# A change to a kernel

A Trainium2 kernel in raw Bass. Each change is traced through the code before it is run; then its result is given, and at the end why.

## The inputs

The reference program's inputs, by name, type and shape:

~~~text
L0_attn_x: float32 [8, 512, 512]
L0_attn_Wq: float32 [512, 2048]
L0_attn_Wk: float32 [512, 2048]
L0_attn_Wv: float32 [512, 2048]
L0_attn_Wg: float32 [512, 48]
L0_attn_Wo: float32 [2048, 512]
L0_ffn_W_r: float32 [512, 1]
L0_ffn_b_r: float32 [1]
L0_ffn_W1: float32 [512, 2048]
L0_ffn_b1: float32 [2048]
L0_ffn_W2: float32 [2048, 512]
L0_ffn_b2: float32 [512]
L0_ffn_position_ids: int32 [4, 1024]
L0_ffn_cache_position: int32 [1024]
~~~

## The kernel

This version passes the check below. Parts that the changes do not touch are left out, as marked.

~~~python
import numpy as np
import concourse.bass as bass
from concourse import mybir
from concourse.alu_op_type import AluOpType as ALU
B, N, D = 8, 512, 512
H, HD = 16, 128
BS = 64
NB = N // BS
WIN = 64
DFF = 4 * 512
# ... lines 11 to 16 stand in the diff
FT = DFF // P
EARLY = 6
BASE = 10000.0
F32, F32R, BF16 = mybir.dt.float32, mybir.dt.float32r, mybir.dt.bfloat16
ACT = mybir.ActivationFunctionType
# ... lines 22 to 27 left out
def consts():
    half = HD // 2
    inv = (np.float32(1.0) / np.float32(BASE) ** (np.arange(half, dtype=np.float32) / np.float32(half))).astype(np.float32)
    th = (np.arange(N, dtype=np.float32)[:, None] * inv[None, :]).astype(np.float32)
    cos, sin = np.cos(th).T.astype(np.float32), np.sin(th).T.astype(np.float32)
    cosk = np.concatenate([cos, cos])
    sink = np.concatenate([-sin, sin])
    rope = np.stack([cosk, sink], 1)
    p = np.arange(P)
    ident = np.eye(P)
    causal = np.where(p[None, :] <= p[:, None], 0.0, -NEG)
    c = np.arange(P + WIN)
    window = np.where((c[None, :] <= p[:, None] + WIN) & (c[None, :] >= p[:, None]), 0.0, -NEG)
    q = p[:, None] + P * np.arange(T)[None, :]
    ends = (np.arange(NB) + 1) * BS - 1
    cmask = np.where(q[:, :, None] >= ends, 0.0, NEG)
    some = (q >= ends[0]) / BS
    before = np.where(p[:, None] < p[None, :], 1.0, 0.0)
# ... lines 46 to 52 stand in the diff
for _n, _w in (("ident", P), ("window", P + WIN), ("cmask", T * NB), ("some", T)):
    MISC[_n] = (_at, _at + _w)
    _at += _w
MISCW = _at
class Region:
    def __init__(self, nc, at):
        self.nc, self.at = nc, at
    def __call__(self, name, shape, dt=F32):
# ... lines 61 to 63 left out
        t = self.nc.alloc_sbuf_tensor_at(name, shape, dt, offset=self.at)
        self.at += -(-n // 32) * 32
        return t
def f32(ap):
    return ap.bitcast(F32)
def build(nc, x, wq, wk, wv, wg, wo, wr, br, w1, b1, w2, b2, rope_d, misc_d, late_d, out):
# ... lines 70 to 76 left out
    banks = [nc.alloc_psum_tensor(f"bank{i}", [P, 512], F32) for i in range(8)]
    o_dram = nc.dram_tensor("o_scratch", [H * B, P, N], F32, kind="Internal").ap()
    def m(name):
        a, b = MISC[name]
        return misc[:, a:b]
# ... lines 82 to 87 left out
    chunks = Chunks(nc, Region(nc, xt_at), wo, o_dram)
    attend(nc, phase, banks, m, gates, gates_full, xt_hi, xt_lo, weights, rope_d, misc_d, o_dram, gates_dram, chunks)
    project_and_route(nc, xt_at, chunks, banks, m, late_d, x, wr, br, w1, b1, w2, b2, out)
class Weights:
    def __init__(self, nc, r, wq, wk, wv):
        self.nc = nc
        self.at = r.at
# ... lines 95 to 105 left out
    def load(self, sp, p, k, s):
        sp.dma_start(self.raw[k][s][:], self.dram[k][:, :, bass.ds(p * (2 * HD) + s * HD, HD)]).then_inc(self.loaded[k][s], 16)
    def load_v(self, sp, p):
        if not (isinstance(p, int) and p == 0):
            sp.wait_ge(self.v_split, p * 2)
        sp.dma_start(self.v_raw[:], self.dram[2][:, :, bass.ds(p * (2 * HD), 2 * HD)]).then_inc(self.v_loaded, 16)
    def high(self, act, p, k, s):
        act.wait_ge(self.loaded[k][s], p * 16 + 16)
        self.nc.scalar.activation(self.hi[k][s][:], self.raw[k][s][:], ACT.Copy).then_inc(self.split[k][s], 1)
    def high_v(self, act, p):
        act.wait_ge(self.v_loaded, p * 16 + 16)
        self.nc.scalar.activation(self.v_hi[:], self.v_raw[:], ACT.Copy).then_inc(self.v_split, 1)
    def low(self, eng, ops, p, k, s):
        eng.wait_ge(self.split[k][s], p * 2 + 1)
        ops.tensor_tensor(self.lo[k][s][:], self.raw[k][s][:], f32(self.hi[k][s][:]), ALU.subtract).then_inc(self.split[k][s], 1)
    def low_v(self, eng, ops, p):
        eng.wait_ge(self.v_split, p * 2 + 1)
        ops.tensor_tensor(self.v_lo[:], self.v_raw[:], f32(self.v_hi[:]), ALU.subtract).then_inc(self.v_split, 1)
def normalise(nc, phase, banks, misc, m, gates, xt_hi, xt_lo, x, wg, misc_d, weights):
# ... lines 125 to 137 left out
    S = nc.alloc_semaphore
# ... lines 139 to 148 left out
    with nc.Block() as block:
# ... lines 150 to 165 left out
        def _(pool):
            g = nc.gpsimd
            def refine(i):
                pool.wait_ge(inverted, i + 1)
                g.tensor_tensor(yy[:, i], y[:, i], y[:, i], ALU.mult).then_inc(newton, 1)
                pool.wait_ge(newton, i * NN + 1)
                g.tensor_tensor(yy[:, i], yy[:, i], ve[:, i], ALU.mult).then_inc(newton, 1)
                pool.wait_ge(newton, i * NN + 2)
                g.tensor_scalar(yy[:, i], yy[:, i], -0.5, 1.5, ALU.mult, ALU.add).then_inc(newton, 1)
                pool.wait_ge(newton, i * NN + 3)
                g.tensor_tensor(y[:, i], yy[:, i], y[:, i], ALU.mult).then_inc(newton, 1)
                pool.wait_ge(newton, i * NN + 4)
                g.tensor_scalar(minus[:, i], y[:, i], -1.0, None, ALU.mult).then_inc(newton, 1)
                pool.wait_ge(newton, i * NN + 5)
                g.tensor_tensor(minus[:, i], minus[:, i], mv[:, i, :, 0], ALU.mult).then_inc(newton, 1)
# ... lines 181 to 184 left out
            g.tensor_tensor(wg_lo[:], wg_raw, f32(wg_hi[:]), ALU.subtract).then_inc(wg_split, 1)
# ... lines 186 to 191 left out
        def _(dve):
            v = nc.vector
            def measure(i):
# ... lines 195 to 204 left out
                v.tensor_scalar(ve[:, i], mv[:, i, :, 1], EPS, None, ALU.add).then_inc(ve_ready, 1)
# ... lines 206 to 208 left out
            def low(i):
                for c in range(C):
                    dve.wait_ge(xt_hi_ready, i * C + c + 1)
                    v.tensor_tensor(xt_lo[:, i, c, :], xbank(i, c)[:, :], f32(xt_hi[:, i, c, :]), ALU.subtract).then_inc(xt_lo_ready, 1)
# ... lines 213 to 224 left out
        def _(act):
# ... lines 226 to 233 left out
            def high(i):
                for c in range(C):
                    act.wait_ge(xt_transposed, i * C + c + 1)
                    nc.scalar.activation(xt_hi[:, i, c, :], xbank(i, c)[:, :], ACT.Copy).then_inc(xt_hi_ready, 1)
            def copy_gates(i):
# ... lines 239 to 241 left out
                nc.scalar.activation(ge[i % 2][:], banks[6][:, :], ACT.Copy).then_inc(g_copied, 1)
            def place_gates(i):
                act.wait_ge(g_turned, i + 1)
                turned = banks[7][:, :].rearrange("p (t q) -> p t q", t=T)[:, :, 0:3 * H].rearrange("p t (r g s) -> p s t r g", r=3, s=2)
                for s in range(2):
                    nc.scalar.activation(gates_v[:, i, s], turned[:, s], ACT.Copy).then_inc(g_placed, 1)
# ... lines 248 to 251 left out
            nc.scalar.activation(wg_hi[:], wg_raw, ACT.Copy).then_inc(wg_split, 1)
# ... lines 253 to 276 left out
                        last = nc.tensor.transpose(xbank(i, c)[:, t * P:(t + 1) * P], xin[i % NX][:, t, c * P:(c + 1) * P], m("ident"))
# ... lines 278 to 292 left out
                    last = nc.tensor.transpose(banks[7][:, t * P:(t + 1) * P], ge[i % 2][:, t * P:(t + 1) * P], m("ident"))
# ... lines 294 to 305 left out
def attend(nc, phase, banks, m, gates, gates_full, xt_hi, xt_lo, weights, rope_d, misc_d, o_dram, gates_dram, chunks):
# ... lines 307 to 330 left out
    S = nc.alloc_semaphore
# ... lines 332 to 374 left out
    with nc.Block() as block:
        @block.sync
        def _(sp):
# ... lines 378 to 381 left out
            def store(p, k, j):
                u = unit(p, k, j)
                if j < 3:
                    p, k = (p, k - 1) if not (isinstance(k, int) and k == 0) else (p - 1, 3)
                    j += 4
                j -= 3
                sp.wait_ge(out_evacuated, u - 1)
                sp.dma_start(o_dram[bass.ds(p * PAIR + k * 2 + (j % 2) * B + j // 2, 1)].rearrange("o p n -> p (o n)"), o_sb[:])\
                    .then_inc(out_slot_free, 16)
# ... lines 391 to 397 left out
            def body(p, k, j, project=True, output=True, gate=False, ahead=False, split=False):
                u = unit(p, k, j)
                if output:
                    store(p, k, j)
                if project:
                    swap(u, 0)
                if gate:
                    load_gates(p)
                if split is not False:
                    sp.wait_ge(projected[0], split * PAIR - 1 + j % 2)
                    weights.load(sp, split, 0, j % 2)
                if project:
                    if output:
                        sp.wait_ge(out_slot_free, (u - 2) * 16 + 16)
                    swap(u, 1)
                if split is not False:
                    sp.wait_ge(projected[1], split * PAIR - 1 + j % 2)
                    weights.load(sp, split, 1, j % 2)
                if ahead is not False:
                    weights.load_v(sp, ahead)
# ... lines 418 to 451 left out
        def _(pool):
# ... lines 453 to 460 left out
            def low(u, k):
                pool.wait_ge(hi_done[k], u + 1)
                nc.gpsimd.tensor_tensor(qk_lo[k][:], s_full[k][:], f32(qk_hi[k][:]), ALU.subtract).then_inc(lo_done[k], 1)
            def body(p, k, j, split=False):
                u = unit(p, k, j)
                turn(u, 0)
                turn(u, 1)
                low(u, 0)
                low(u, 1)
                if split is not False:
                    if j % 2:
                        weights.low_v(pool, nc.gpsimd, split)
                    weights.low(pool, nc.gpsimd, split, 1, j % 2)
# ... lines 474 to 490 left out
        def _(pe):
# ... lines 492 to 499 left out
            def project_values(b, s):
                for i in range(2):
                    out = banks[7][:, :].rearrange("p (a i d) -> p i a d", a=2, i=2)[:, i]
                    at = (2 * s + i) * P
# ... lines 504 to 510 left out
            def body(p, k, j, project=True, score=True, end=True):
                u = unit(p, k, j)
                begun = isinstance(u, int) and u == 0
# ... lines 514 to 536 left out
                if end:
# ... lines 538 to 540 left out
                    for g, js in enumerate(((0,), (1,), (2, 3))):
                        if project and g:
                            pe.wait_ge(evacuated[2 - g], u + 1)
                        at = 0
# ... lines 545 to 555 left out
                if end:
# ... lines 557 to 559 left out
                    for i in range(T):
# ... lines 561 to 564 left out
                        slot = value_slot((j - 2) % 4, i)
# ... lines 566 to 585 left out
        def _(act):
# ... lines 587 to 592 left out
            def high(u, k):
# ... lines 594 to 596 left out
                nc.scalar.activation(qk_hi[k][:], s_full[k][:], ACT.Copy).then_inc(hi_done[k], 1)
            def pt_high(u, g):
                w = (512, 384, 384)[g]
                act.wait_ge(pt_ready, (u - 2) * 3 + g + 1)
                nc.scalar.activation(pt_hi[:, PTOFF[g]:PTOFF[g] + w], banks[PT_BANK[g]][:, 0:w], ACT.Copy).then_inc(pt_hi_done, 1)
# ... lines 602 to 611 left out
            def output_out(u):
                act.wait_ge(out_ready, u - 2)
                act.wait_ge(out_slot_free, (u - 3) * 16 + 16)
                nc.scalar.activation(o_sb[:], banks[6][:, :], ACT.Copy).then_inc(out_evacuated, 1)
# ... lines 616 to 621 left out
            def values_high(u, j):
                act.wait_ge(projected[2], u)
                a, b = value_slots((j - 1) % 4)
                nc.scalar.activation(v_hi[:, a:b + 1:b - a].rearrange("p a i d -> p a (i d)"),
                                     banks[7][:, :].rearrange("p (a n) -> p a n", a=2), ACT.Copy).then_inc(v_hi_done, 1)
            def body(p, k, j, project=True, score=True, end=True, values=True, output=True, split=False):
                u = unit(p, k, j)
                if output:
                    output_out(u)
                if project:
                    evacuate(u, 0)
                if end:
                    mix_far(u - 2, 2)
                    mix_far(u - 2, 1)
                if values:
                    values_high(u, j)
                if project:
                    evacuate(u, 1)
                if end:
                    for g in range(3):
                        pt_high(u, g)
                if score:
                    exp_of_row(u, 3)
                    exp_of_window(u, 3)
                if project:
                    high(u, 0)
                if split is not False:
                    weights.high(act, split, 0, j % 2)
                if score:
                    exp_of_row(u, 2)
                    exp_of_window(u, 2)
                    exp_of_row(u, 1)
                    exp_of_window(u, 1)
                    act.wait_ge(cmp_step, (u - 1) * NC + 3)
                    nc.scalar.activation(sc, sc, ACT.Exp).then_inc(exp_cmp, 1)
                    exp_of_row(u, 0)
                    exp_of_window(u, 0)
                if project:
                    high(u, 1)
                if split is not False:
                    if j % 2:
                        act.wait_ge(projected[2], split * PAIR)
                        weights.high_v(act, split)
                    weights.high(act, split, 1, j % 2)
# ... lines 666 to 688 left out
        def _(dve):
            def read(v, t):
# ... lines 691 to 695 left out
                nc.vector.tensor_tensor_reduce(out=win[:, t, lo:], in0=n[:, k0:k1], in1=m("window")[:, lo:], scale=1.0, scalar=3e38,
                                               op0=ALU.add, op1=ALU.min, accum_out=shift2[:, t:t + 1]).then_inc(win_masked, 1)
                nc.vector.reduce_sum(sc[:, t, 0:nb], n[:, 0:nb * BS].rearrange("p (n s) -> p n s", s=BS), AX.X).then_inc(row_read, 1)
            def mask(v, t):
                block = banks[t][:, t * P:(t + 1) * P]
                dve.wait_ge(scores_ready, v * T + scored_at[t])
                nc.vector.tensor_tensor(block, block, causal[:], ALU.add).then_inc(causal_masked, 1)
            def pt_low(u, g):
                w = (512, 384, 384)[g]
                dve.wait_ge(pt_hi_done, (u - 2) * 3 + g + 1)
                nc.vector.tensor_tensor(pt_lo[:, PTOFF[g]:PTOFF[g] + w], banks[PT_BANK[g]][:, 0:w],
                                        f32(pt_hi[:, PTOFF[g]:PTOFF[g] + w]), ALU.subtract).then_inc(pt_lo_done, 1)
            def mix(t, part, to):
                b0, b1 = part
# ... lines 710 to 721 left out
            def mix_window(v, t):
                lo, k0, k1 = near(t)
                dve.wait_ge(near_mixed, v * T + mixed_at[t])
                nc.vector.scalar_tensor_tensor(out=probs[:, E1OFF[t] + k0:E1OFF[t] + k1], in0=win[:, t, lo:], scalar=coef[:, 2, t:t + 1],
                                               in1=banks[t][:, k0:k1], op0=ALU.mult, op1=ALU.add).then_inc(probs_ready, 1)
            def values_low(u, j):
                a, b = value_slots(j)
                dve.wait_ge(v_hi_done, u + 1)
                nc.vector.tensor_tensor(v_lo[:, a:b + 1:b - a].rearrange("p a i d -> p a (i d)"),
                                        banks[7][:, :].rearrange("p (a n) -> p a n", a=2),
                                        f32(v_hi[:, a:b + 1:b - a]).rearrange("p a i d -> p a (i d)"), ALU.subtract).then_inc(v_lo_done, 1)
            def body(p, k, j, project=True, score=True, end=True, split=False):
# ... lines 734 to 743 left out
                if score:
# ... lines 745 to 749 left out
                    nc.vector.scalar_tensor_tensor(out=sc, in0=sc, scalar=-1.0 / BS,
                                                   in1=m("cmask").rearrange("p (t n) -> p t n", n=NB),
                                                   op0=ALU.mult, op1=ALU.add).then_inc(cmp_step, 1)
# ... lines 753 to 755 left out
                    nc.vector.tensor_tensor(sc, sc, mc[:].rearrange("p (t o) -> p t o", o=1).to_broadcast([P, T, NB]),
                                            ALU.subtract).then_inc(cmp_step, 1)
# ... lines 758 to 764 left out
                    nc.vector.tensor_tensor(coef[:, 0:2], rc[:, 0:2], gate[:, 0:2], ALU.mult).then_inc(cmp_step, 1)
                    dve.wait_ge(cmp_step, v * NC + 6)
                    nc.vector.tensor_tensor(cb[:], sc, coef[:, 0, :].rearrange("p (t o) -> p t o", o=1).to_broadcast([P, T, NB]),
                                            ALU.mult).then_inc(cmp_step, 1)
# ... lines 769 to 773 left out
                    nc.vector.tensor_tensor(coef[:, 2], rc[:, 2], gate[:, 2], ALU.mult).then_inc(win_step, 1)
# ... lines 775 to 798 left out
            nc.vector.tensor_tensor(gc, gc, m("some").rearrange("p (a t) -> p a t", a=1).to_broadcast([P, U, T]),
                                    ALU.mult).then_inc(zeros_set, 1)
# ... lines 801 to 815 left out
class Chunks:
    def __init__(self, nc, r, wo, o_dram):
# ... lines 818 to 833 left out
        S = nc.alloc_semaphore
# ... lines 835 to 844 left out
    def high_first(self, act, k):
        act.wait_ge(self.raw_loaded[0], k * 16 + 16)
        self.nc.scalar.activation(self.wo_hi[:, k * self.G:(k + 1) * self.G, :], self.o_raw[0][:], ACT.Copy).then_inc(self.wo_hi_split, 1)
# ... lines 848 to 850 left out
        self.nc.scalar.activation(self.o_hi[k % 2][:], self.o_raw[1][:], ACT.Copy).then_inc(self.hi_split, 1)
    def low_wo(self, dve, k):
        dve.wait_ge(self.wo_hi_split, k + 1)
        self.nc.vector.tensor_tensor(self.wo_lo[:, k * self.G:(k + 1) * self.G, :], self.o_raw[0][:],
                                     f32(self.wo_hi[:, k * self.G:(k + 1) * self.G, :]), ALU.subtract).then_inc(self.wo_lo_split, 1)
    def low(self, pool, b, k, slot):
        pool.wait_ge(self.hi_split, b * self.K + k + 1)
        self.nc.gpsimd.tensor_tensor(self.o_lo[k % 2][:], self.o_raw[slot][:], f32(self.o_hi[k % 2][:]),
                                     ALU.subtract).then_inc(self.lo_split, 1)
def project_and_route(nc, at, chunks, banks, m, late_d, x, wr, br, w1, b1, w2, b2, out):
# ... lines 861 to 869 stand in the diff
    wo_lo_split = chunks.wo_lo_split
    xin = r("xin2", [P, T, D])
# ... lines 872 to 879 stand in the diff
    br_all = r("br_all", [P, 1])
    b2_all = r("b2_all", [P, D])
    stats, mv = r("stats2", [P, T, 6]), r("mv2", [P, T, 2])
    ve, sd, y, yy = (r(f"{k}_2", [P, T]) for k in ("ve", "sd", "y", "yy"))
    wraw, wcol, count, sel, unsel, selcum, slot_sb = (r(k, [P, T]) for k in ("wraw", "wcol", "count", "sel", "unsel", "selcum", "slot_sb"))
    wsel = r("wsel", [P, T])
    assert r.at <= nc.sbuf_usable_end, r.at
    S = nc.alloc_semaphore
    small_loaded = S("small_loaded")
# ... lines 889 to 900 stand in the diff
    def wait_used(eng):
        eng.wait_ge(chunk_used, B * K + 2)
    def wait_raw_free(eng):
        eng.wait_ge(lo_split, B * K - 1)
# ... lines 905 to 912 stand in the diff
        def _(sp):
            def load_o(b, k):
                sp.wait_ge(lo_split, b * K + k - 1)
                sp.dma_start(o_raw[k % 2][:], o_v[:, k * G:(k + 1) * G, bass.ds(b, 1), :].rearrange("p g o n -> p (g o) n"))\
                    .then_inc(raw_loaded[k % 2], 16)
            def load_x(b):
                sp.wait_ge(x1_ready, b * T + 1)
                sp.dma_start(xin[:], x[bass.ds(b, 1)].rearrange("o (t p) d -> p (o t) d", p=P)).then_inc(x_loaded, 16)
            def body(b, more):
                if more:
                    for k in range(1, K):
                        load_o(b + 1, k)
                        if k == 1:
                            load_x(b + 1)
                    if more != "next":
                        load_o(b + 2, 0)
                else:
# ... lines 930 to 936 stand in the diff
                    sp.dma_start(wr_all[:], wr.rearrange("d o -> o d").to_broadcast([P, D])).then_inc(small_loaded, 16)
                    sp.dma_start(late[:], late_d).then_inc(small_loaded, 16)
                    sp.dma_start(b2_all[:], b2.rearrange("(o d) -> o d", o=1).to_broadcast([P, D])).then_inc(small_loaded, 16)
                    sp.dma_start(br_all[:], br.rearrange("(o d) -> o d", o=1).to_broadcast([P, 1])).then_inc(small_loaded, 16)
# ... lines 941 to 947 left out
        def _(act):
            def high(b, k):
                act.wait_ge(raw_loaded[k % 2], b * 32 + (k // 2) * 16 + 48)
                act.wait_ge(chunk_used, b * K + k + 1)
                nc.scalar.activation(o_hi[k % 2][:], o_raw[k % 2][:], ACT.Copy).then_inc(hi_split, 1)
            def body(b, more):
                if more:
                    high(b + 1, 1)
                else:
                    first(0)
                act.wait_ge(step, b * NS + 9)
                nc.scalar.activation(sd[:], ve[:], ACT.Sqrt).then_inc(sd_ready, 1)
                if more:
                    high(b + 1, 2)
                    high(b + 1, 3)
                    if more == "next":
                        first(-1)
                    else:
                        high(b + 2, 0)
                else:
                    for f in range(1, EARLY):
                        first(f)
# ... lines 970 to 977 stand in the diff
            high(1, 0)
            batches(act, body)
            rest()
        @block.gpsimd
        def _(pool):
# ... lines 983 to 985 left out
            nc.gpsimd.memset(ve[:], 0.0).then_inc(base_stored, 16)
            for k in range(1, K):
                chunks.low(pool, 0, k, 1)
            with pool.Fori(0, B - 1) as b:
                for k in range(K):
                    chunks.low(pool, b + 1, k, k % 2)
# ... lines 992 to 996 left out
        def _(pe):
# ... lines 998 to 1015 left out
            def body(b, more):
                if more:
                    chunk(b + 1, 0)
                    chunk(b + 1, 1)
                else:
                    pe.wait_ge(x1_ready, B * T + 1)
                    first(0)
                    first(1)
                    first(2)
                pe.wait_ge(diag_ready, b * T + T)
                nc.tensor.matmul(banks[4 if more else 6][:, :], ones, diag[:], start=True, stop=True).then_inc(row_ready, 1)
                if more:
                    chunk(b + 1, 2)
                else:
                    first(3)
                    first(4)
                pe.wait_ge(sel_ready, b + 1)
                nc.tensor.matmul(banks[5 if more else 6][:, 0:T], before, sel[:], start=True, stop=False)
                nc.tensor.matmul(banks[5 if more else 6][:, 0:T], ones, selcum[:], start=False, stop=True).then_inc(slot_ready, 1)
                if more:
                    chunk(b + 1, 3, rows=range(0, T // 2))
                else:
                    first(5)
                pe.wait_ge(onehot_ready, b * T + T)
                for c in range(C):
                    for t in range(T):
                        last = nc.tensor.matmul(banks[6][:, c * P:(c + 1) * P], z2[:, t, c * P:(c + 1) * P], onehot[:, t, :],
# ... lines 1043 to 1050 stand in the diff
                chunk(0, k, first=True)
            first, rest = ex_tensor(pe)
            batches(pe, body)
            rest()
        @block.vector
        def _(dve):
            v = nc.vector
            def body(b, more):
                at = [0]
                def after():
                    dve.wait_ge(step, b * NS + at[0])
                def did(ins):
                    ins.then_inc(step, 1)
                    at[0] += 1
                dve.wait_ge(x_loaded, b * 16 + 16)
                dve.wait_ge(base_stored, b * 16 + 16)
                for t in range(T):
# ... lines 1068 to 1071 left out
                    v.tensor_tensor(x1[:, t], xin[:, t], banks[t][:, :], ALU.add).then_inc(x1_ready, 1)
# ... lines 1073 to 1088 left out
                did(v.tensor_tensor(yy[:], yy[:], ve[:], ALU.mult))
                after()
                did(v.tensor_scalar(yy[:], yy[:], -0.5, 1.5, ALU.mult, ALU.add))
                after()
                did(v.tensor_tensor(y[:], yy[:], y[:], ALU.mult))
                after()
                for t in range(T):
                    v.tensor_scalar(z2[:, t], x1[:, t], mv[:, t, 0:1], y[:, t:t + 1], ALU.subtract, ALU.mult).then_inc(z2_ready, 1)
                if not more:
                    first(1)
                dve.wait_ge(small_loaded, 64)
                for t in range(T):
                    dve.wait_ge(z2_ready, b * T + t + 1)
                    after()
                    did(v.tensor_tensor_reduce(out=junk[:], in0=z2[:, t], in1=wr_all[:], scale=1.0, scalar=0.0,
# ... lines 1104 to 1110 stand in the diff
                if not more:
                    first(2)
                dve.wait_ge(row_ready, b + 1)
                for t in range(T):
                    after()
                    did(v.tensor_scalar(junk[:], banks[4 if more else 6][:, :], wcol[:, t:t + 1], None, ALU.is_ge, ALU.add,
                                        accum_out=count[:, t:t + 1]))
                after()
                did(v.tensor_scalar(sel[:], count[:], float(KTOP), None, ALU.is_lt))
                after()
                did(v.tensor_copy(selcum[:, 1:2], sel[:, 0:1]))
                v.tensor_tensor(wsel[:], wcol[:], sel[:], ALU.mult)
                v.tensor_scalar(unsel[:], sel[:], -1.0, 1.0, ALU.mult, ALU.add).then_inc(step, 1)
                at[0] += 1
# ... lines 1125 to 1127 left out
                v.tensor_tensor(selcum[:, 3:4], selcum[:, 2:3], sel[:, 2:3], ALU.add).then_inc(sel_ready, 1)
                if not more:
                    first(3)
                for t in range(T):
                    v.scalar_tensor_tensor(out=x1[:, t], in0=z2[:, t], scalar=unsel[:, t:t + 1], in1=x1[:, t],
                                           op0=ALU.mult, op1=ALU.add).then_inc(x1_kept, 1)
# ... lines 1134 to 1136 left out
                did(v.tensor_copy(slot_sb[:], banks[5 if more else 6][:, 0:T]))
                after()
                for t in range(T):
                    v.tensor_scalar(onehot[:, t], slots, slot_sb[:, t:t + 1], sel[:, t:t + 1],
                                    ALU.is_equal, ALU.mult).then_inc(onehot_ready, 1)
                if not more:
                    first(5)
                for t in range(T):
                    dve.wait_ge(x1_kept, b * T + t + 1)
                    v.scalar_tensor_tensor(out=x1[:, t], in0=b2_all[:], scalar=wsel[:, t:t + 1], in1=x1[:, t],
                                           op0=ALU.mult, op1=ALU.add).then_inc(base_ready, 1)
                dve.wait_ge(zsel_hi_done, b + 1)
                v.tensor_tensor(zsel_lo[:, :, bass.ds(b * P, P)], banks[6][:, :].rearrange("p (c s) -> p c s", c=C),
# ... lines 1150 to 1162 stand in the diff
    NG = B // GB
    w1_raw, w2_raw = ([raw(f"{n}{s}", [P, 512]) for s in range(2)] for n in ("w1_raw", "w2_raw"))
    w1_hi, w1_lo, w2_hi, w2_lo = ([split(f"{n}{s}", [P, 512], F32R) for s in range(2)] for n in ("w1_hi", "w1_lo", "w2_hi", "w2_lo"))
    assert raw.at <= chunks.raw_at[1] and split.at <= chunks.split_at[1]
    b1_sb = tail("b1_sb", [P, FT])
# ... lines 1168 to 1176 stand in the diff
    S = nc.alloc_semaphore
    bias_loaded = S("bias_loaded")
    w_loaded = [S("w12_loaded0"), S("w12_loaded1")]
# ... lines 1180 to 1203 stand in the diff
                return
            load_ahead(pair, s, f)
        def load_ahead(pair, s, f):
            if not (isinstance(pair, int) and pair == 0):
                sp.wait_ge(w1_lo_done, pair * 2 + s - 1)
# ... lines 1209 to 1232 stand in the diff
                for s in range(2):
                    load_ahead(0, s, s)
                    if s == 0:
                        sp.dma_start(b1_sb[:], b1).then_inc(bias_loaded, 16)
            early(f, load)
        def rest():
            wait_used(sp)
# ... lines 1240 to 1258 stand in the diff
            for raw, hi, lo, hi_done, lo_done in ((w1_raw, w1_hi, w1_lo, w1_hi_done, w1_lo_done),
# ... lines 1260 to 1268 stand in the diff
            raw, hi, done = ((w1_raw, w1_hi, w1_hi_done), (w2_raw, w2_hi, w2_hi_done))[which]
            act.wait_ge(w_loaded[s], pair * 32 + 32)
# ... lines 1271 to 1277 stand in the diff
                high(0, *nxt)
            act.wait_ge(hid_ready, pair * 2 + s + 1)
# ... lines 1280 to 1298 stand in the diff
                high(0, 0, 0)
                high(1, 0, 0)
                act.wait_ge(bias_loaded, 16)
            else:
# ... lines 1303 to 1310 stand in the diff
            pe.wait_ge(w1_lo_done, pair * 2 + s + 1)
            k = 0
            for c in range(C):
                for w, z in ((w1_hi, zsel_hi), (w1_hi, zsel_lo), (w1_lo, zsel_hi)):
                    last = nc.tensor.matmul(banks[4 + s][:, :], w[s][:, c * P:(c + 1) * P], z[:, c, g * GB * P:(g + 1) * GB * P],
# ... lines 1316 to 1340 stand in the diff
            pe.wait_ge(hid_lo_done, pair * 2 + s + 1)
# ... lines 1342 to 1361 stand in the diff
                hidden(0, 0, 0)
            early(f, lambda *at: step(0, *at))
# ... lines 1364 to 1402 stand in the diff
        "L0_ffn_W1", "L0_ffn_b1", "L0_ffn_W2", "L0_ffn_b2"]
def given(inputs):
    a = {n: np.ascontiguousarray(inputs[n]) for n in _INS}
    a["L0_ffn_b1"] = np.ascontiguousarray(a["L0_ffn_b1"].reshape(FT, P).T)
    a["rope"], a["misc"], a["late"] = consts()
    return a
def kernel(**inputs):
# ... lines 1410 to 1413 left out
    for name, a in given(inputs).items():
        arrays[f"in_{name}"] = a
        args.append(nc.dram_tensor(f"in_{name}", a.shape, mybir.dt.from_np(a.dtype), kind="ExternalInput").ap())
    out = nc.dram_tensor("out", (B, N, D), F32, kind="ExternalOutput").ap()
# ... lines 1418 to 1420 left out
~~~

## The check

Each version is built for the chip and then run in the instruction-level simulator with its race detector on. The run must end, and the outputs must be finite and agree with the reference within bounds. A version can fail by a data race, a semaphore race, a deadlock, NaN or inf, wrong values, a read of memory that it has not written, or a refusal by the build. The simulator fills memory that was never written with NaN and refuses most reads of bytes that still belong to an earlier tile.

## Change 1, to the kernel above

~~~diff
--- before.py
+++ after.py
@@ -11,6 +11,7 @@
 KTOP = int(0.125 * 1024)
 EPS = 1e-5
 NEG = -1e30
+FAR = 1e6
 P = 128
 T = N // P
 C = D // P
@@ -46,7 +47,7 @@
     slot = np.broadcast_to(p[None, :], (P, P))
     ones = np.ones((P, P))
     misc = np.concatenate([x.reshape(P, -1) for x in (ident, window, cmask, some, causal)], 1)
-    late = np.concatenate([before, slot, ones], 1)
+    late = np.concatenate([before, slot, ones, p[:, None]], 1)
     return rope.reshape(P, -1).astype(np.float32), misc.astype(np.float32), late.astype(np.float32)
 MISC = {}
 _at = 0
@@ -861,9 +862,8 @@
     r = Region(nc, chunks.end)
     zsel_hi = r("zsel_hi", [P, C, B * P], F32R)
     zsel_lo = r("zsel_lo", [P, C, B * P], F32R)
-    place = r("place", [P, B, N], F32R)
-    weight = r("weight", [P, B, T])
-    base_dram = nc.dram_tensor("base_scratch", [B, P, T, D], F32, kind="Internal").ap()
+    info = r("info", [P, B, 4])
+    tags = r("tags", [P, T, 4])
     G, K, wo_hi, wo_lo = chunks.G, chunks.K, chunks.wo_hi, chunks.wo_lo
     o_raw, o_hi, o_lo, o_v = chunks.o_raw, chunks.o_hi, chunks.o_lo, chunks.o_v
     raw_loaded, hi_split, lo_split, chunk_used = chunks.raw_loaded, chunks.hi_split, chunks.lo_split, chunks.chunk_used
@@ -872,8 +872,9 @@
     x1 = r("x1", [P, T, D])
     z2 = r("z2", [P, T, D])
     wr_all = r("wr_all", [P, D])
-    late = r("late", [P, 3 * P])
+    late = r("late", [P, 3 * P + 1])
     before, slots, ones = (late[:, k * P:(k + 1) * P] for k in range(3))
+    number = late[:, 3 * P:3 * P + 1]
     junk = r("junk", [P, D])
     diag = r("diag", [P, N])
     onehot = r("onehot", [P, T, P])
@@ -889,12 +890,13 @@
     x_loaded, acc_ready, x1_ready = S("x2_loaded"), S("acc_ready"), S("x1_ready")
     step, sd_ready, z2_ready = S("route_step"), S("sd2_ready"), S("z2_ready")
     diag_ready, row_ready, sel_ready, slot_ready = S("diag_ready"), S("row_ready"), S("sel_ready"), S("slot_ready")
-    onehot_ready, zsel_ready, place_ready = S("onehot_ready"), S("zsel_ready"), S("place_ready")
-    zsel_hi_done, zsel_lo_done, place_done = S("zsel_hi_done"), S("zsel_lo_done"), S("place_done")
+    onehot_ready, zsel_ready, info_ready = S("onehot_ready"), S("zsel_ready"), S("info_ready")
+    zsel_hi_done, zsel_lo_done, info_done = S("zsel_hi_done"), S("zsel_lo_done"), S("info_done")
+    tags_set = S("tags_set")
     x1_kept, base_ready, base_stored = S("x1_kept"), S("base_ready"), S("base_stored")
     NS = 4 + 4 + 1 + 5 + T + 1 + 1 + T + 1 + 3 + 1
     def batches(eng, body):
-        with eng.Fori(0, B - 2) as b:
+        for b in range(B - 2):
             body(b, True)
         body(B - 2, "next")
         body(B - 1, False)
@@ -905,8 +907,8 @@
     def wait_split_free(eng):
         eng.wait_ge(chunk_used, B * K + 1)
     ex_sync, ex_gpsimd, ex_scalar, ex_tensor, ex_vector = experts(
-        nc, at, chunks, r, banks, zsel_hi, zsel_lo, place, weight, base_dram,
-        (wait_used, wait_raw_free, wait_split_free, zsel_lo_done, place_done, base_stored), w1, b1, w2, b2, out)
+        nc, at, chunks, r, banks, zsel_hi, zsel_lo, info,
+        (wait_used, wait_raw_free, wait_split_free, zsel_lo_done, info_done, base_stored), w1, b1, w2, b2, out)
     assert r.at <= nc.sbuf_usable_end, r.at
     with nc.Block() as block:
         @block.sync
@@ -930,7 +932,7 @@
                     for f in range(EARLY + 2):
                         first(f)
                 sp.wait_ge(base_ready, b * T + T)
-                sp.dma_start(base_dram[bass.ds(b, 1)].rearrange("o p t d -> p (o t) d"), x1[:]).then_inc(base_stored, 16)
+                sp.dma_start(out[b].rearrange("(t p) d -> p t d", p=P), x1[:]).then_inc(base_stored, 16)
             for k in range(1, K):
                 chunks.load_first(sp, k)
                 if k == 1:
@@ -970,8 +972,8 @@
                 act.wait_ge(zsel_ready, b + 1)
                 nc.scalar.activation(zsel_hi[:, :, bass.ds(b * P, P)], banks[6][:, :].rearrange("p (c s) -> p c s", c=C),
                                      ACT.Copy).then_inc(zsel_hi_done, 1)
-                act.wait_ge(place_ready, b + 1)
-                nc.scalar.activation(place[:, bass.ds(b, 1), :], banks[7][:, :], ACT.Copy).then_inc(place_done, 1)
+                act.wait_ge(info_ready, b + 1)
+                nc.scalar.activation(info[:, b, :], banks[7][:, 0:4], ACT.Copy).then_inc(info_done, 1)
             for k in range(1, K):
                 chunks.high_first(act, k)
             first, rest = ex_scalar(act)
@@ -1043,8 +1045,8 @@
                                                 start=(t == 0), stop=(t == T - 1))
                 last.then_inc(zsel_ready, 1)
                 for t in range(T):
-                    last = nc.tensor.transpose(banks[7][:, t * P:(t + 1) * P], onehot[:, t, :], m("ident"))
-                last.then_inc(place_ready, 1)
+                    last = nc.tensor.matmul(banks[7][:, 0:4], onehot[:, t, :], tags[:, t, :], start=(t == 0), stop=(t == T - 1))
+                last.then_inc(info_ready, 1)
                 if more:
                     chunk(b + 1, 3, rows=range(T // 2, T))
             for k in range(K):
@@ -1104,7 +1106,11 @@
                                                op0=ALU.mult, op1=ALU.add, accum_out=wraw[:, t:t + 1]))
                 after()
                 did(v.tensor_scalar(wcol[:], wraw[:], br_all[:, 0:1], None, ALU.add))
-                did(v.tensor_scalar(weight[:, bass.ds(b, 1), :], wraw[:].rearrange("p (o t) -> p o t", o=1), br_all[:, 0:1], None, ALU.add))
+                if b:
+                    dve.wait_ge(info_done, b)
+                else:
+                    dve.wait_ge(tags_set, 2 + T)
+                did(v.tensor_scalar(tags[:, :, 1], wraw[:], br_all[:, 0:1], None, ALU.add))
                 after()
                 for t in range(T):
                     v.tensor_scalar(diag[:, t * P:(t + 1) * P], m("ident"), wcol[:, t:t + 1], None, ALU.mult).then_inc(diag_ready, 1)
@@ -1150,13 +1156,19 @@
                                 f32(zsel_hi[:, :, bass.ds(b * P, P)]), ALU.subtract).then_inc(zsel_lo_done, 1)
                 assert at[0] == NS, (at[0], NS)
             v.memset(selcum[:], 0.0)
+            v.memset(tags[:], 0.0).then_inc(tags_set, 1)
+            dve.wait_ge(tags_set, 1)
+            v.memset(tags[:, :, 2], 1.0).then_inc(tags_set, 1)
+            dve.wait_ge(small_loaded, 64)
+            for t in range(T):
+                v.tensor_scalar(tags[:, t, 0:1], number, float(t * P), None, ALU.add).then_inc(tags_set, 1)
             for k in range(1, K):
                 chunks.low_wo(dve, k)
             first, rest = ex_vector(dve)
             batches(dve, body)
             rest()
-def experts(nc, at, chunks, tail, banks, zsel_hi, zsel_lo, place, weight, base_dram, routed, w1, b1, w2, b2, out):
-    wait_used, wait_raw_free, wait_split_free, zsel_lo_done, place_done, base_stored = routed
+def experts(nc, at, chunks, tail, banks, zsel_hi, zsel_lo, info, routed, w1, b1, w2, b2, out):
+    wait_used, wait_raw_free, wait_split_free, zsel_lo_done, info_done, base_stored = routed
     r = Region(nc, at)
     raw, split, apart = Region(nc, chunks.raw_at[0]), Region(nc, chunks.split_at[0]), Region(nc, chunks.raw_at[1])
     GB = 4
@@ -1168,9 +1180,10 @@
     hid = [r(f"hid{s}", [P, GB * P]) for s in range(2)]
     hid_hi = [r(f"hid_hi{s}", [P, GB * P], F32R) for s in range(2)]
     hid_lo = [apart(f"hid_lo{s}", [P, GB * P], F32R) for s in range(2)]
-    ff_hi, ff_lo = r("ff_hi", [P, GB, D], F32R), r("ff_lo", [P, GB, D], F32R)
-    NBASE = 4
-    base = [r(f"base{s}", [P, T, D]) for s in range(NBASE)]
+    rows = r("rows", [P, B, D])
+    away = tail("away", [P, B])
+    row_at = tail("row_at", [P, B], mybir.dt.int32)
+    out_rows = out.rearrange("b n d -> (b n) d")
     assert r.at <= chunks.raw_at[0] and apart.at <= chunks.split_at[0]
     w1_v = w1.rearrange("(c p) f -> p c f", p=P)
     w2_v = w2.rearrange("(f p) d -> f p d", p=P)
@@ -1180,24 +1193,12 @@
     w1_hi_done, w1_lo_done, w2_hi_done, w2_lo_done = S("w1_hi_done"), S("w1_lo_done"), S("w2_hi_done"), S("w2_lo_done")
     hid_ready, gelu_done, hid_hi_done, hid_lo_done = S("hid_ready"), S("gelu_done"), S("hid_hi_done"), S("hid_lo_done")
     step_done, ffacc_ready = S("step_done"), S("ffacc_ready")
-    ff_hi_done, ff_lo_done = S("ff_hi_done"), S("ff_lo_done")
-    spread_ready, final_ready = S("spread_ready"), S("final_ready")
-    base_loaded = [S(f"base_loaded{s}") for s in range(NBASE)]
-    stored = [S(f"stored{s}") for s in range(NBASE)]
-    def spread_bank(n):
-        return 6 + n % 2 if n < GB * T else 4 + n % T
+    rows_cleared, at_step, rows_loaded, final_ready, rows_stored = S("rows_cleared"), S("at_step"), S("rows_loaded"), S("final_ready"), S("rows_stored")
     def early(f, body):
         body(f // 2, f % 2, f, f == 0, False)
     def tiles(eng, g, body, begun=EARLY):
-        if g:
-            for f in range(FT):
-                body(g * FT // 2 + f // 2, f % 2, f, f == 0, f == FT - 1)
-            return
-        with eng.Fori(begun // 2, FT // 2 - 1) as pair:
-            for s in range(2):
-                body(pair, s, pair * 2 + s, False, False)
-        for s in range(2):
-            body(FT // 2 - 1, s, FT - 2 + s, False, s == 1)
+        for f in range(0 if g else begun, FT):
+            body(g * FT // 2 + f // 2, f % 2, f, f == 0, f == FT - 1)
     def sync(sp):
         def load(pair, s, f, first, last):
             if isinstance(pair, int) and pair % (FT // 2) == 0:
@@ -1209,24 +1210,6 @@
                 sp.wait_ge(w2_lo_done, pair * 2 + s - 1)
             sp.dma_start(w1_raw[s][:].rearrange("p (c f) -> p c f", c=C), w1_v[:, :, bass.ds(f * P, P)]).then_inc(w_loaded[s], 16)
             sp.dma_start(w2_raw[s][:], w2_v[bass.ds(f, 1)].rearrange("o p d -> p (o d)")).then_inc(w_loaded[s], 16)
-        def load_base(n):
-            b, t = divmod(n, T)
-            if b >= NBASE and t == 0:
-                sp.wait_ge(stored[b % NBASE], 16 * T * (b // NBASE))
-            if t == 0:
-                sp.wait_ge(base_stored, 16 * (b + 2))
-            sp.dma_start(base[b % NBASE][:, t], base_dram[b, :, t]).then_inc(base_loaded[b % NBASE], 16)
-        def store(n):
-            b, t = divmod(n, T)
-            sp.wait_ge(final_ready, n + 1)
-            sp.dma_start(out[b, t * P:(t + 1) * P, :], base[b % NBASE][:, t]).then_inc(stored[b % NBASE], 16)
-        def load_and_store(pair, s, f, first, last):
-            load(pair, s, f, first, last)
-            if f >= 3:
-                store(f - 3)
-            for n in [f + T] if f < FT // 2 else [2 * f - FT // 2 + T, 2 * f - FT // 2 + T + 1]:
-                if n < (B - 2) * T:
-                    load_base(n)
         def first(f):
             if f == 0:
                 wait_raw_free(sp)
@@ -1240,19 +1223,9 @@
             tiles(sp, 0, load, begun=EARLY + 2)
             for s in range(2):
                 load_ahead(FT // 2, s, s)
-            for n in range(T):
-                load_base(n)
-            tiles(sp, 1, load_and_store)
-            for n in range((B - 2) * T, (B - 1) * T):
-                load_base(n)
-            for n in range(FT - 3, FT):
-                store(n)
-            for n in range((B - 1) * T, B * T):
-                load_base(n)
-            for n in range(FT, B * T):
-                store(n)
-            for s in range(NBASE):
-                sp.wait_ge(stored[s], 16 * T * (B // NBASE))
+            tiles(sp, 1, load)
+            sp.wait_ge(base_stored, 16 * (B + 1))
+            sp.wait_ge(rows_stored, 16 * B)
         return first, rest
     def gpsimd(pool):
         def low(pair, s, f, first, last):
@@ -1260,9 +1233,32 @@
                                                   (w2_raw, w2_hi, w2_lo, w2_hi_done, w2_lo_done)):
                 pool.wait_ge(hi_done, pair * 2 + s + 1)
                 nc.gpsimd.tensor_tensor(lo[s][:], raw[s][:], f32(hi[s][:]), ALU.subtract).then_inc(lo_done, 1)
+        def fetch(b):
+            pool.wait_ge(info_done, b + 1)
+            nc.gpsimd.tensor_scalar(away[:, b:b + 1], info[:, b, 2:3], -FAR, FAR + b * N, ALU.mult, ALU.add).then_inc(at_step, 1)
+            pool.wait_ge(at_step, 2 * b + 1)
+            nc.gpsimd.tensor_tensor(row_at[:, b:b + 1], away[:, b:b + 1], info[:, b, 0:1], ALU.add).then_inc(at_step, 1)
+            pool.wait_ge(at_step, 2 * b + 2)
+            pool.wait_ge(rows_cleared, 1)
+            pool.wait_ge(base_stored, 16 * (b + 2))
+            nc.gpsimd.indirect_dma_start(rows[:, b, :], None, out_rows, bass.IndirectOffsetOnAxis(ap=row_at[:, b:b + 1], axis=0),
+                                         bounds_check=B * N - 1, oob_is_err=False).then_inc(rows_loaded, 16)
+        def put_back(b):
+            pool.wait_ge(final_ready, b + 1)
+            nc.gpsimd.indirect_dma_start(out_rows, bass.IndirectOffsetOnAxis(ap=row_at[:, b:b + 1], axis=0), rows[:, b, :], None,
+                                         bounds_check=B * N - 1, oob_is_err=False).then_inc(rows_stored, 16)
+        def low_and_rows(pair, s, f, first, last):
+            low(pair, s, f, first, last)
+            g = pair // (FT // 2)
+            if 8 <= f < 8 + GB:
+                fetch(g * GB + f - 8)
+            if g and 2 <= f < 2 + GB:
+                put_back(f - 2)
         def rest():
             for g in range(NG):
-                tiles(pool, g, low)
+                tiles(pool, g, low_and_rows)
+            for q in range(GB):
+                put_back(GB + q)
         return lambda f: early(f, low), rest
     def scalar(act):
         def high(which, pair, s):
@@ -1271,7 +1267,7 @@
             if not (isinstance(pair, int) and pair == 0):
                 act.wait_ge((hid_ready, step_done)[which], pair * 2 + s - 1)
             nc.scalar.activation(hi[s][:], raw[s][:], ACT.Copy).then_inc(done, 1)
-        def body(pair, s, f, first, last, rows=None):
+        def body(pair, s, f, first, last):
             nxt = (pair + s, 1 - s)
             end = last and pair == B * P * FT // (GB * P) // 2 - 1
             if not end:
@@ -1280,19 +1276,8 @@
             nc.scalar.activation(hid[s][:], banks[4 + s][:, :], ACT.Gelu_apprx_tanh, bias=b1_sb[:, bass.ds(f, 1)]).then_inc(gelu_done, 1)
             act.wait_ge(gelu_done, pair * 2 + s + 1)
             nc.scalar.activation(hid_hi[s][:], hid[s][:], ACT.Copy).then_inc(hid_hi_done, 1)
-            if first and rows is not None:
-                split_rows(rows)
             if not end:
                 high(1, *nxt)
-        def split_rows(g):
-            for q in range(GB):
-                if q < GB - 1:
-                    act.wait_ge(ffacc_ready, g * (GB - 1) + q + 1)
-                else:
-                    act.wait_ge(step_done, FT if g < NG - 1 else NG * FT - 1)
-                nc.scalar.activation(ff_hi[:, q], banks[q][:, :], ACT.Copy).then_inc(ff_hi_done, 1)
-        def body_and_rows(pair, s, f, first, last):
-            body(pair, s, f, first, last, rows=0)
         def first(f):
             if f < 0:
                 wait_split_free(act)
@@ -1303,8 +1288,7 @@
                 early(f, body)
         def rest():
             tiles(act, 0, body)
-            tiles(act, 1, body_and_rows)
-            split_rows(1)
+            tiles(act, 1, body)
         return first, rest
     def tensor(pe):
         def hidden(g, pair, s):
@@ -1316,25 +1300,12 @@
                                             start=(k == 0), stop=(k == 3 * C - 1))
                     k += 1
             last.then_inc(hid_ready, 1)
-        def spread(b, t):
-            n = b * T + t
-            pe.wait_ge(ff_lo_done, b + 1)
-            if n >= 2:
-                pe.wait_ge(final_ready, n - (T - 1) if n >= GB * T + T else min(n - 1, GB * T))
-            for k, v in enumerate((ff_hi, ff_lo)):
-                last = nc.tensor.matmul(banks[spread_bank(n)][:, :], place[:, b, t * P:(t + 1) * P], v[:, b % GB],
-                                        start=(k == 0), stop=(k == 1))
-            last.then_inc(spread_ready, 1)
         def step(g, pair, s, f, first, last):
             if not last:
                 hidden(g, pair + s, 1 - s)
             elif g + 1 < NG:
                 pe.wait_ge(zsel_lo_done, B)
-                pe.wait_ge(place_done, B)
                 hidden(g + 1, pair + s, 1 - s)
-            if g:
-                for n in range(f - 1 if f else 0, f + 1 if last else f):
-                    spread((g - 1) * GB + n // T, n % T)
             if g == NG - 1 and isinstance(f, int) and f == FT - 2:
                 return
             pe.wait_ge(w2_lo_done, pair * 2 + s + 1)
@@ -1342,20 +1313,14 @@
             both = g == NG - 1 and last
             for q in range(GB):
                 if g and first:
-                    pe.wait_ge(ff_lo_done, (g - 1) * GB + q + 1)
+                    pe.wait_ge(final_ready, (g - 1) * GB + q + 1)
                 for i in ((0, 1) if both else (s,)):
                     for k, (h, w) in enumerate(((hid_hi, w2_hi), (hid_hi, w2_lo), (hid_lo, w2_hi))):
                         ins = nc.tensor.matmul(banks[q][:, :], h[i][:, q * P:(q + 1) * P], w[i][:],
                                                start=(first and k == 0), stop=(last and i == s and k == 2))
                 if last and q < GB - 1:
                     ins.then_inc(ffacc_ready, 1)
-                if both and q:
-                    if q == GB - 1:
-                        ins.then_inc(step_done, 1)
-                    for t in range(T):
-                        spread(g * GB + q - 1, t)
-            if not both:
-                ins.then_inc(step_done, 1)
+            ins.then_inc(step_done, 1)
         def first(f):
             if f == 0:
                 pe.wait_ge(zsel_lo_done, GB)
@@ -1364,39 +1329,32 @@
         def rest():
             tiles(pe, 0, lambda *at: step(0, *at))
             tiles(pe, 1, lambda *at: step(1, *at))
-            for t in range(T):
-                spread(B - 1, t)
         return first, rest
     def vector(dve):
         def low(pair, s, f, first, last):
             dve.wait_ge(hid_hi_done, pair * 2 + s + 1)
             nc.vector.tensor_tensor(hid_lo[s][:], hid[s][:], f32(hid_hi[s][:]), ALU.subtract).then_inc(hid_lo_done, 1)
-        def low_rows(g, q):
-            dve.wait_ge(ff_hi_done, g * GB + q + 1)
-            nc.vector.tensor_tensor(ff_lo[:, q], banks[q][:, :], f32(ff_hi[:, q]), ALU.subtract).then_inc(ff_lo_done, 1)
-        def final(b, t):
-            n = b * T + t
-            if t == 0:
-                dve.wait_ge(base_loaded[b % NBASE], 16 * T * (b // NBASE + 1))
-            dve.wait_ge(spread_ready, n + 1)
-            nc.vector.scalar_tensor_tensor(out=base[b % NBASE][:, t], in0=banks[spread_bank(n)][:, :], scalar=weight[:, b, t:t + 1],
-                                           in1=base[b % NBASE][:, t], op0=ALU.mult, op1=ALU.add).then_inc(final_ready, 1)
+        def final(b):
+            g, q = divmod(b, GB)
+            dve.wait_ge(rows_loaded, 16 * (b + 1))
+            if q < GB - 1:
+                dve.wait_ge(ffacc_ready, g * (GB - 1) + q + 1)
+            else:
+                dve.wait_ge(step_done, FT if g < NG - 1 else NG * FT - 1)
+            nc.vector.scalar_tensor_tensor(out=rows[:, b, :], in0=banks[q][:, :], scalar=info[:, b, 1:2], in1=rows[:, b, :],
+                                           op0=ALU.mult, op1=ALU.add).then_inc(final_ready, 1)
         def low_and_final(pair, s, f, first, last):
             low(pair, s, f, first, last)
             if first:
                 for q in range(GB):
-                    low_rows(0, q)
-            for n in range(f - 1 if f else 0, f + 1 if last else f):
-                final(n // T, n % T)
+                    final(q)
         def rest():
+            wait_used(dve)
+            nc.vector.memset(rows[:], 0.0).then_inc(rows_cleared, 1)
             tiles(dve, 0, low)
             tiles(dve, 1, low_and_final)
-            low_rows(1, 0)
             for q in range(GB):
-                if q + 1 < GB:
-                    low_rows(1, q + 1)
-                for t in range(T):
-                    final(GB + q, t)
+                final(GB + q)
         return lambda f: early(f, low), rest
     return sync, gpsimd, scalar, tensor, vector
 _INS = ["L0_attn_x", "L0_attn_Wq", "L0_attn_Wk", "L0_attn_Wv", "L0_attn_Wg", "L0_attn_Wo", "L0_ffn_W_r", "L0_ffn_b_r",
~~~

### Trace

1. The hunks, in order.
- Constants: `FAR = 1e6`; `late` gains a column `p`.
- Routing buffers: `place`, `weight` and `base_dram` go; `info` [P,8,4] and `tags` [P,4,4] arrive, with `number`.
- Semaphores: `place_*` becomes `info_*`, and `tags_set` is new. `batches` and `tiles` are unrolled.
- Sync: x1 is stored straight into `out[b]`.
- ACT: copies `banks[7][:, 0:4]` to `info`.
- PE: four matmuls onehot x tags into bank 7 replace four transposes.
- DVE: fills `tags`.
- Experts: `ff_hi`, `ff_lo`, `base` and the spread matmuls go. `rows`, `away`, `row_at`, indirect `fetch` and `put_back` on GpSimd, and `final(b)` on DVE arrive.

2. Are all `tags` columns written before PE reads them? `v.memset(tags[:], 0.0)` raises `tags_set` to 1 and is waited on. Column 2 raises it to 2, and four column 0 writes raise it to 6. Batch 0 waits `tags_set, 2 + T` = 6. Column 1 is written through `did`, and later `after()` calls cover it before `onehot_ready`, on which PE waits. Column 3 keeps zero. All four are covered.

3. May column 1 be overwritten too early? In batch b the DVE waits `info_done` >= b. ACT raises that only after `info_ready` b, which follows the last tags matmul of batch b-1. For b=7 the value is 7. The same chain protects bank 7: PE's next write follows `onehot_ready`, which follows that wait. The number of `did` calls is unchanged, so `NS` holds.

4. Does the earlier `dve.wait_ge(small_loaded, 64)` block a load? The four small DMAs (64 in total) are issued in the k == 1 branch, after `load_first(sp, 1)` and before k=2. The DVE has yet to run `low_wo` for k=1, but a load of k=1 can need only the low of k=0, which comes before this loop. The waits inside `load_first` are left out; no cycle shows in the printed lines.

5. Matmul shapes: `onehot[:, t, :]` is [128,128] and `tags[:, t, :]` is [128,4], both F32, with `start` at t=0 and `stop` at t=3 in one bank with no other open group. A slot gets token number, weight and 1; an empty slot gets zeros. Column 0 is t*128+p, at most 511.

6. Row indices. For a filled slot: -1e6 + 1e6 + 512b, plus the token, at most 4095. For an empty one: 1e6 + 512b, beyond `bounds_check` 4095 and skipped with `oob_is_err=False`. All are integers below 2^24, so the int32 output is exact. `at_step` reaches 2b+1, then 2b+2, each waited on by its producer's engine. Empty rows hold zero from the memset, which is awaited through `rows_cleared`.

7. Is the row in `out` landed before the gather? `base_stored` starts with 16 from GpSimd, and each store adds 16. The store of b+1 needs `base_ready`, behind the DVE's wait for b*16+32. So 16*(b+2) proves store b. The final wait 16*9=144 equals 16+8*16. Fetch 0 may run beside the store of batch 7 and fetch 4 beside put_back 0; the actual DRAM rows are disjoint.

8. Unrolling. Group 0 begins at f=6 (8 for loads) and has pairs 3..7; group 1 has pairs 8..15. `load` returns for pair 8, preloaded by `load_ahead(FT // 2, s, s)`. `last` is true only at f=15, as before.

9. PSUM banks 0..3 between groups. `final(q)` waits `ffacc_ready` 1, 2, 3, and for q=3 `step_done` 16. PE's group 1 first step waits `final_ready` q+1 before writing bank q. At the end the targets are 4, 5, 6 and 31; step f=14 of group 1 returns early, giving 15 increments there, so 31 is reachable. The removed spread took banks 6, 7 with it.

10. Memory. `rows` takes 16 KiB where `ff_hi`, `ff_lo` and 32 KiB of `base` stood. Its memset follows `wait_used(dve)`, the guard the former loads used. Tail growth is tiny against the removed `place` of 16 KiB.

11. Does `rows_loaded` prove which gather landed? GpSimd issues fetch 0, 1, 2, 3 at f=8..11 of group 0, each with `.then_inc(rows_loaded, 16)` on one semaphore. Between fetch 0 and fetch 1 it waits on `info_done`, `at_step`, `rows_cleared`, `base_stored` and the weight high splits. None of these follows from `rows_loaded` reaching 16.

12. The consumer: `final(0)` runs `dve.wait_ge(rows_loaded, 16 * (b + 1))`, that is 16. With up to four gathers open, total possible is 64, and 16 may come from fetch 1, or from a mix of engine completions. The Trainium skill's DMA page says that two DMAs in flight sharing one semaphore can let a wait for the earlier one pass before it has landed, and that one queue does not order completions. `final(0)` then reads and overwrites `rows[:, 0, :]`.

13. Does something else close it? `final(0)` also waits `ffacc_ready` 1 at the end of group 0, which implies GpSimd passed its low of f=15 and so issued all four fetches. Issue is not completion. For b=3 the wait for 64 is the full sum and is sound; b=0, 1, 2 are not. Group 1 repeats it: fetch 4..7 are issued at f=8..11, waits are 80, 96, 112 and 128, and only the last is complete. Other loads here use one semaphore per slot (`w_loaded[s]`, `raw_loaded[k % 2]`) with reissue gated.

14. `rows_stored` is shared by eight scatters but awaited only at 128, the total. `put_back(b)` waits `final_ready` b+1, whose DVE increments arrive in order. Pool's put_back 0 at f=2 of group 1 follows the finals after f=0, so no cycle arises.

15. Ranking. The routing, index, bank and deadlock checks close. The open item is the partial wait on `rows_loaded`: increments of several unordered gathers can meet it. A race detector would name the semaphore first, and values would probably still be right. The remaining doubt is whether the checker treats one GpSimd queue as completing in order, which would let the version pass. The forecast is a semaphore race at `final(0)`'s wait.

Verdict before the run: it fails with a semaphore race (chance of passing: 40 in 100).

### Result

The version was refused by the build.

~~~text
AssertionError: tensor_tensor on nc.gpsimd: an integer add needs in0, in1 and out of one dtype, got dt.float32, dt.float32 and dt.int32 (neuron-cc: NCC_EBIR028 "Integer TensorTensor operation add requires matching dtypes for all operands"); convert first, or use nc.vector.tensor_tensor
  line 1259, in rest: tiles(pool, g, low_and_rows)
  line 1201, in tiles: body(g * FT // 2 + f // 2, f % 2, f, f == 0, f == FT - 1)
  line 1254, in low_and_rows: fetch(g * GB + f - 8)
  line 1240, in fetch: nc.gpsimd.tensor_tensor(row_at[:, b:b + 1], away[:, b:b + 1], info[:, b, 0:1], ALU.add).then_inc(at_step, 1)
~~~

## Trying a fix

The build refuses `fetch`'s add into `row_at`: `nc.gpsimd.tensor_tensor` takes float32 `away` and float32 `info[:, b, 0:1]` but writes int32. Step 6 checked only that the integers are exact. The change set this off by declaring `row_at` as int32 for the indirect DMA's offsets. The sum therefore stays in float32 `away`, and a `tensor_copy` converts it, so `at_step` gains three counts per fetch, awaited as 3b+1, 3b+2 and 3b+3. No other printed GpSimd `tensor_tensor` mixes integer and float.

Steps 11 to 13 found a second fault behind the refusal: `final(0)` waits for 16 on `rows_loaded` while four unordered gathers raise it. `GB` semaphores cure it: gather b+4 follows `put_back(b)`, hence `final(b)`'s wait.

~~~diff
--- before.py
+++ after.py
@@ -1194,5 +1194,6 @@
     hid_ready, gelu_done, hid_hi_done, hid_lo_done = S("hid_ready"), S("gelu_done"), S("hid_hi_done"), S("hid_lo_done")
     step_done, ffacc_ready = S("step_done"), S("ffacc_ready")
-    rows_cleared, at_step, rows_loaded, final_ready, rows_stored = S("rows_cleared"), S("at_step"), S("rows_loaded"), S("final_ready"), S("rows_stored")
+    rows_cleared, at_step, final_ready, rows_stored = S("rows_cleared"), S("at_step"), S("final_ready"), S("rows_stored")
+    rows_loaded = [S(f"rows_loaded{q}") for q in range(GB)]
     def early(f, body):
         body(f // 2, f % 2, f, f == 0, False)
@@ -1237,11 +1238,13 @@
             pool.wait_ge(info_done, b + 1)
             nc.gpsimd.tensor_scalar(away[:, b:b + 1], info[:, b, 2:3], -FAR, FAR + b * N, ALU.mult, ALU.add).then_inc(at_step, 1)
-            pool.wait_ge(at_step, 2 * b + 1)
-            nc.gpsimd.tensor_tensor(row_at[:, b:b + 1], away[:, b:b + 1], info[:, b, 0:1], ALU.add).then_inc(at_step, 1)
-            pool.wait_ge(at_step, 2 * b + 2)
+            pool.wait_ge(at_step, 3 * b + 1)
+            nc.gpsimd.tensor_tensor(away[:, b:b + 1], away[:, b:b + 1], info[:, b, 0:1], ALU.add).then_inc(at_step, 1)
+            pool.wait_ge(at_step, 3 * b + 2)
+            nc.gpsimd.tensor_copy(row_at[:, b:b + 1], away[:, b:b + 1]).then_inc(at_step, 1)
+            pool.wait_ge(at_step, 3 * b + 3)
             pool.wait_ge(rows_cleared, 1)
             pool.wait_ge(base_stored, 16 * (b + 2))
             nc.gpsimd.indirect_dma_start(rows[:, b, :], None, out_rows, bass.IndirectOffsetOnAxis(ap=row_at[:, b:b + 1], axis=0),
-                                         bounds_check=B * N - 1, oob_is_err=False).then_inc(rows_loaded, 16)
+                                         bounds_check=B * N - 1, oob_is_err=False).then_inc(rows_loaded[b % GB], 16)
         def put_back(b):
             pool.wait_ge(final_ready, b + 1)
@@ -1337,5 +1340,5 @@
         def final(b):
             g, q = divmod(b, GB)
-            dve.wait_ge(rows_loaded, 16 * (b + 1))
+            dve.wait_ge(rows_loaded[q], 16 * (g + 1))
             if q < GB - 1:
                 dve.wait_ge(ffacc_ready, g * (GB - 1) + q + 1)
~~~

All operands of the add are now float32, and the copy converts integers below 2^24 exactly. Each GpSimd result is awaited before its reader. The per-slot waits of 16 and 32 each count completed gathers of their own slot only. Three more semaphores are allocated than in the failing version, no buffer grows. What remains open is whether the indirect DMAs, never yet built here, are accepted, and whether their dynamic rows in `out` are tracked exactly by the race detector. Chance of passing: 66 in 100.

The patched version passed the check.

The run confirms that the whole patch builds and passes the simulator's check; it was not run on a chip. The two repairs were not tested apart, so the race was not shown alone. The patch cures both faults by the code and keeps the gather and scatter design. It gives up no overlap between gathers and adds one Pool instruction and wait per fetch. "checked only" is too narrow: step 6 also checked `at_step` and the bounds.

## Why change 1 failed

The deciding rule comes from the message: a GpSimd `tensor_tensor` add with an integer output needs one dtype for all three operands. The GPSIMD page of the Trainium skill describes an exact, wrapping add when all three share one 32-bit integer dtype. Before the change no integer index existed: transposed one-hot matrices placed the rows by matmul.

The second fault follows another rule. An increment that a wait did not count is safe if it is ordered after the wait, or after the increments that the wait counted. Gathers 1 to 3 were ordered after neither `final(0)`'s wait nor gather 0's completion. Before the change, `base_loaded` had one semaphore per buffer, was awaited at the full total of that buffer's loads, and its reuse was gated by `stored`.

On a chip. The build refuses this version, so no program exists and nothing reaches a chip.

The trace in hindsight. Step 6 went wrong: "All are integers below 2^24, so the int32 output is exact." It checked the values and assumed that a GpSimd `tensor_tensor` may add two F32 operands into int32. The declarations of `away`, `row_at` and `info` called for a comparison of dtypes. Step 5 noted the dtypes of the matmul operands, but no step compared those of this add, and step 15 wrongly counted the index checks as closed.

Steps 11 to 13 rightly named a second fault in the shared `rows_loaded`, by the code and the DMA page's warning. The build stopped before it could show, and no run had it without the dtype fault. Ranking the race first was wrong, since a build refusal precedes any simulated race.

To carry over. When a GpSimd `tensor_tensor` add writes an integer output, compare the declared dtypes of `in0`, `in1` and `out`, not only the values. A result that fits exactly in the output dtype does not make the operand mix legal.
